# Input statistics pass of the first sweep rescheduled: one chunk per step, eleven chunks ahead, with the group-norm chain and the ScalarE normalise moved earlier

A Trainium2 kernel in raw Bass, reviewed for correctness before it was run.

## The reference

~~~python
import numpy as np
import jax
import jax.numpy as jnp
def _softmax(x, axis=-1):
    return jax.nn.softmax(x, axis=axis)
def _gelu(x):
    return jax.nn.gelu(x, approximate=True)
def _silu(x):
    return jax.nn.silu(x)
def _sigmoid(x):
    return jax.nn.sigmoid(x)
def _layernorm(x, axis=-1, eps=1e-5):
    m = jnp.mean(x, axis=axis, keepdims=True)
    v = jnp.var(x, axis=axis, keepdims=True)
    return (x - m) / jnp.sqrt(v + eps)
def _scatter_add(tgt, idx, src, axis=0):
    return tgt.at[idx].add(src)
def _segment_sum(src, seg, n):
    return jax.ops.segment_sum(src, seg, n)
kernel_name = 'mk_conv_preact_d1_conv_nchw512_05ad7e'
def setup_inputs(seed: int = 0):
    np.random.seed(seed)
    _w = jnp.asarray
    def _rec_inputs():
        import jax
        import jax.numpy as jnp
        _gk = jax.random.key(seed)
        x = -8.268e-05 + 0.9999 * jax.random.normal(jax.random.fold_in(_gk, 1), (32, 512, 56, 56), jnp.float32)
        return x
    x = _rec_inputs()
    def _L0_conv_setup():
        import jax, jax.numpy as jnp
        import numpy as np
        IN_C = 512
        OUT_C = 512
        S = 1
        EPS = 1e-05
        key = jax.random.key(seed)
        k1, k2 = jax.random.split(key)
        x = jax.random.normal(k1, (32, IN_C, 56, 56), dtype=jnp.float32)
        conv = jax.random.normal(k2, (IN_C + (OUT_C - 1) * S, 1, 1), dtype=jnp.float32)
        gamma = jnp.ones((OUT_C,), dtype=jnp.float32)
        beta = jnp.zeros((OUT_C,), dtype=jnp.float32)
        return {'x': x, 'conv': conv, 'gamma': gamma, 'beta': beta}
    _L0_conv_all = _L0_conv_setup()
    _L0_conv_in = {k: v for k, v in _L0_conv_all.items() if k in ('conv', 'gamma', 'beta', )}
    del _L0_conv_all
    return {
        "x": x,
        "L0_conv_conv": _L0_conv_in["conv"],
        "L0_conv_gamma": _L0_conv_in["gamma"],
        "L0_conv_beta": _L0_conv_in["beta"],
    }
def reference(x, L0_conv_conv, L0_conv_gamma, L0_conv_beta):
    import jax
    import jax.numpy as jnp
    def _L0_conv_ref(x, conv, gamma, beta):
        import jax, jax.numpy as jnp
        import numpy as np
        IN_C = 512
        OUT_C = 512
        S = 1
        EPS = 1e-05
        idx = jnp.arange(IN_C)[None, :] + S * jnp.arange(OUT_C)[:, None]
        kernel = conv[:, 0, 0][idx]
        out = jnp.einsum('bchw,oc->bohw', x, kernel)
        mean = jnp.mean(out, axis=(0, 2, 3), keepdims=True)
        var = jnp.var(out, axis=(0, 2, 3), keepdims=True)
        out = (out - mean) * jax.lax.rsqrt(var + EPS)
        out = out * gamma[None, :, None, None] + beta[None, :, None, None]
        return jax.nn.relu(out)
    def _gn(v, G=32, eps=1e-5):
        B_, C_, H_, W_ = v.shape
        g = v.reshape(B_, G, C_ // G, H_, W_)
        m = jnp.mean(g, axis=(2, 3, 4), keepdims=True)
        s = jnp.var(g, axis=(2, 3, 4), keepdims=True)
        return ((g - m) / jnp.sqrt(s + eps)).reshape(v.shape)
    def _ln_c(v, eps=1e-6):
        m = jnp.mean(v, axis=1, keepdims=True)
        s = jnp.var(v, axis=1, keepdims=True)
        return (v - m) / jnp.sqrt(s + eps)
    def _ln_t(v, eps=1e-5):
        m = jnp.mean(v, axis=-1, keepdims=True)
        s = jnp.var(v, axis=-1, keepdims=True)
        return (v - m) / jnp.sqrt(s + eps)
    def _to_tokens(v):
        B_, C_, H_, W_ = v.shape
        return v.reshape(B_, C_, H_ * W_).transpose(0, 2, 1)
    def _from_tokens(t, like):
        B_, C_, H_, W_ = like.shape
        return t.transpose(0, 2, 1).reshape(B_, C_, H_, W_)
    x = x + _L0_conv_ref(_gn(x), L0_conv_conv, L0_conv_gamma, L0_conv_beta)
    return x
_drawn_inputs = setup_inputs
def setup_inputs(seed=0):
    import zlib
    import numpy as np
    out = dict(_drawn_inputs(seed))
    spreads = {'L0_conv_gamma': (1.0, 0.2), 'L0_conv_beta': (0.0, 0.1)}
    factors = {}
    for name, (base, spread) in spreads.items():
        noise = np.random.default_rng([zlib.crc32(name.encode()), seed]).standard_normal(out[name].shape)
        drawn = base * np.exp(spread * noise) if base else spread * noise
        out[name] = jnp.asarray(drawn.astype(out[name].dtype))
    for name, factor in factors.items():
        out[name] = (out[name] * factor).astype(out[name].dtype)
    return out
~~~

## The kernel before

This version passed the check below.

~~~python
from contextlib import ExitStack
import numpy as np
import concourse.bass as bass
from concourse import mybir
F32 = mybir.dt.float32
F16 = mybir.dt.float16
ALU = mybir.AluOpType
ACT = mybir.ActivationFunctionType
AX_X = mybir.AxisListType.X
P = 128
GROUPS = 32
GN_EPS = 1e-5
BN_EPS = 1e-5
G_SCALE = 64.0
W_MAX = 1024.0
SPILLED = (2, 4, 6, 9, 11, 13)
THREE = (0, 2, 3, 4, 6, 7, 9, 10, 11, 13)
STORE_LAG = 4
def conv_block_kernel(nc, x, conv, gamma, beta, group_avg, out):
    B, C, S = x.shape
    CT = C // P
    NCH = 7
    N = S // NCH
    PAIRS = B // 2
    U = 2 * NCH
    WCOLS = (2 * CT - 1) * P
    DCOLS = (CT - 1) * P
    NBANK = 7
    TAPS = conv.shape[0]
    NSP = len(SPILLED)
    FORMED = [l for l in range(U) if l not in SPILLED]
    NF = len(FORMED)
    assert NF % 2 == 0 and FORMED[:2] == [0, 1]
    NT = len(THREE)
    CH = CT // 2
    YS = 3
    YT = NSP // YS
    SPLITS = 3
    assert NSP % YS == 0 and NT % 2 == 0 and set(SPILLED) <= set(THREE)
    BLOCKS = []
    for l in range(U):
        if l in THREE:
            BLOCKS += [(l, "both", 0), (l, "both", 1), (l, "low", 0), (l, "high", 0), (l, "low", 1), (l, "high", 1)]
        else:
            BLOCKS += [(l, "whole", ot) for ot in range(CT)]
    NB = len(BLOCKS)
    FIRST = [min(b for b in range(NB) if BLOCKS[b][0] == l) for l in range(U)] + [NB]
    SUMS = [(0, "low", 0), (2, "high", 0), (1, "low", 1), (3, "high", 1)]
    RESULTS = []
    for l in range(U):
        if l in SPILLED:
            RESULTS.append((l, 0))
        else:
            r = FORMED.index(l) - 2
            RESULTS.append((FORMED[r], 0) if r >= 0 else (FORMED[r + NF], -1))
    PLACE = {l: q + (U if offset else 0) for q, (l, offset) in enumerate(RESULTS)}
    RELEASE = [PLACE[FORMED[r - 2]] + 1 - 2 - (U if r < 2 else 0) for r in range(NF)]
    pairs = "(j h) (t p) s -> j h p t s"
    x_v = x.rearrange(pairs, h=2, p=P)
    out_v = out.rearrange(pairs, h=2, p=P)
    y_scratch = nc.dram_tensor("y_scratch", (PAIRS, NSP, P, CT * N), F32, kind="Internal").ap()
    y_v = y_scratch.rearrange("j i p (t s) -> j i p t s", t=CT)
    hankel_src = bass.AP(conv.tensor, 0, [[1, P], [1, WCOLS]])
    conv_rows = bass.AP(conv.tensor, 0, [[0, P], [1, TAPS]])
    with ExitStack() as ctx:
        def sb(name, shape, dt=F32):
            return ctx.enter_context(nc.sbuf_tensor(name, shape, dt))
        def sem(name):
            return ctx.enter_context(nc.semaphore(name))
        xbuf = sb("xbuf", [P, 2, CT, S])
        split = sb("split", [P, SPLITS, 2, CT + CH, N], F16)
        y_sb = sb("y_sb", [P, YS, CT, N])
        work = sb("work", [P, 4 * CT * N])
        hankel = work[:, 0:WCOLS]
        diffs = work[:, WCOLS:WCOLS + 2 * DCOLS].rearrange("p (a u) -> p a u", a=2)
        taps = work[:, WCOLS + 2 * DCOLS:WCOLS + 2 * DCOLS + TAPS]
        chunks = work[:, :].rearrange("p (i t n) -> p i t n", i=4, t=CT)
        y_tmp = chunks[:, 0]
        both_sb = chunks[:, 1].rearrange("p (a t) n -> p a t n", a=2)
        x_sum = chunks[:, 2].rearrange("p (a t) n -> p a t n", a=2)
        g2 = chunks[:, 0:2]
        r2 = chunks[:, 2:4]
        w_hi = sb("w_hi", [P, WCOLS], F16)
        w_lo = sb("w_lo", [P, WCOLS], F16)
        d_hi = sb("d_hi", [P, 2, DCOLS], F16)
        d_lo = sb("d_lo", [P, 2, DCOLS], F16)
        gavg = sb("gavg", [P, P])
        gam = sb("gam", [P, CT])
        bet = sb("bet", [P, CT])
        w_scale = sb("w_scale", [P, 4])
        x_stats = sb("x_stats", [P, CT, NCH, 6])
        x_mv = sb("x_mv", [P, CT, 2])
        g_mean = sb("g_mean", [P, CT])
        dev = sb("dev", [P, CT])
        dev2 = sb("dev2", [P, CT])
        g_e = sb("g_e", [P, CT])
        g_var = sb("g_var", [P, CT])
        g_std = sb("g_std", [P, CT])
        g_r = sb("g_r", [P, CT])
        g_t = sb("g_t", [P, CT])
        coef = sb("coef", [P, 2, 2, CT])
        coef_all = sb("coef_all", [P, B, 2, CT])
        y_stats = sb("y_stats", [P, CT, NCH, 6])
        y_mv = sb("y_mv", [P, CT, B, 2])
        y_mv1 = sb("y_mv1", [P, CT, 2])
        fence = sb("fence", [P, 1])
        m_stats = sb("m_stats", [P, CT, 6])
        m_mv = sb("m_mv", [P, CT, 2])
        v_sum = sb("v_sum", [P, CT])
        b_var = sb("b_var", [P, CT])
        b_std = sb("b_std", [P, CT])
        b_r = sb("b_r", [P, CT])
        b_t = sb("b_t", [P, CT])
        bn_a = sb("bn_a", [P, CT])
        bn_b = sb("bn_b", [P, CT])
        banks = [ctx.enter_context(nc.psum_tensor(f"y_ps{i}", [P, 512], F32)) for i in range(NBANK)]
        stat_ps = ctx.enter_context(nc.psum_tensor("stat_ps", [P, 512], F32))
        banks2 = banks + [stat_ps]
        conv_in = sem("conv_in")
        const_in = sem("const_in")
        x_in = [[sem(f"x_in_{h}_{k}") for k in range(NCH)] for h in range(2)]
        w_ready = sem("w_ready")
        mv_ready = sem("mv_ready")
        gm_ready = sem("gm_ready")
        ge_ready = sem("ge_ready")
        gv_ready = sem("gv_ready")
        var_ready = sem("var_ready")
        std_ready = sem("std_ready")
        coef_ready = sem("coef_ready")
        g_ready = sem("g_ready")
        hi_ready = sem("hi_ready")
        lo_ready = sem("lo_ready")
        lo1_ready = sem("lo1_ready")
        x_sum_ready = sem("x_sum_ready")
        sum_hi_ready = sem("sum_hi_ready")
        sum_lo_ready = sem("sum_lo_ready")
        y_done = sem("y_done")
        both_moved = sem("both_moved")
        y_summed = sem("y_summed")
        y_counted = sem("y_counted")
        y_out = [sem(f"y_out_{i}") for i in range(YS)]
        dve_link = sem("dve_link")
        bvar_ready = sem("bvar_ready")
        bstd_ready = sem("bstd_ready")
        bn_ready = sem("bn_ready")
        y_back = [sem(f"y_back_{i}") for i in range(YS)]
        coef2_ready = sem("coef2_ready")
        g2_ready = sem("g2_ready")
        hi2_ready = sem("hi2_ready")
        lo2_ready = sem("lo2_ready")
        y2_done = sem("y2_done")
        relu_ready = sem("relu_ready")
        spill_link = sem("spill_link")
        sum_ready = sem("sum_ready")
        out_done = [sem(f"out_done_{i}") for i in range(U)]
        block = ctx.enter_context(nc.Block())
        def cols(k):
            return slice(k * N, (k + 1) * N)
        @block.sync
        def _(sp):
            sp.dma_start(taps, conv_rows).then_inc(conv_in, 16)
            sp.dma_start(hankel, hankel_src).then_inc(conv_in, 16)
            sp.dma_start(gavg[:, :], group_avg).then_inc(const_in, 16)
            with nc.allow_non_contiguous_dma(reason="two vectors of 512 values"):
                sp.dma_start(gam[:, :], gamma.rearrange("(t p) -> p t", p=P)).then_inc(const_in, 16)
                sp.dma_start(bet[:, :], beta.rearrange("(t p) -> p t", p=P)).then_inc(const_in, 16)
            def at(view, i, base):
                return view[base] if type(i) is int else view[base:][i]
            def chunk(view, i, base, l):
                return at(view, i, base)[l // NCH][:, :, cols(l % NCH)]
            def load_x(i, base, l):
                h, k = l // NCH, l % NCH
                sp.dma_start(xbuf[:, h, :, cols(k)], chunk(x_v, i, base, l)).then_inc(x_in[h][k], 16)
            def store_y(i, base, l):
                spill = SPILLED.index(l)
                slot = spill % YS
                sp.wait_ge(y_summed, CT * (NT * (i + base) + THREE.index(l) + 1))
                sp.dma_start(at(y_v, i, base)[spill], y_sb[:, slot]).then_inc(y_out[slot], 16)
            for l in range(U):
                load_x(0, 0, l)
            def pair(i, base, first=False, last=False):
                for l in range(U):
                    lagged = (l - 2) % U
                    if lagged in SPILLED and not (first and l < 2):
                        store_y(i, base + (l - 2) // U, lagged)
                    sp.wait_ge(lo_ready, U * (i + base) + l + 1)
                    sp.wait_ge(lo1_ready, U * (i + base) + l + 1)
                    load_x(i, 0 if last else base + 1, l)
            pair(0, 0, first=True)
            with sp.Fori(0, PAIRS - 2) as i:
                pair(i, 1)
            pair(0, PAIRS - 1, last=True)
            for l in range(U - 2, U):
                if l in SPILLED:
                    store_y(0, PAIRS - 1, l)
            def load_y(i, base, spill):
                sp.dma_start(y_sb[:, spill % YS], at(y_v, i, base)[spill]).then_inc(y_back[spill % YS], 16)
            for slot in range(YS):
                sp.wait_ge(y_out[slot], 16 * YT * PAIRS)
                sp.wait_ge(y_counted, CT * (U * (PAIRS - 1) + SPILLED[NSP - YS + slot] + 1))
                load_y(0, 0, slot)
            def store_out(i, base, q):
                l, offset = RESULTS[q]
                sp.wait_ge(sum_ready, U * (i + base) - 2 + q + 1)
                sp.dma_start(chunk(out_v, i, base + offset, l),
                             xbuf[:, l // NCH, :, cols(l % NCH)]).then_inc(out_done[l], 16)
            def reload_x(i, base, l):
                sp.wait_ge(out_done[l], 16 * (i + base))
                load_x(i, base, l)
            def pair2(i, base, first=False, last=False):
                for q in range(U):
                    if first and q < 2:
                        continue
                    store_out(i, base, q)
                    if RESULTS[q][0] in SPILLED:
                        spill = SPILLED.index(RESULTS[q][0]) + YS
                        if spill < NSP:
                            load_y(i, base, spill)
                        elif not last:
                            load_y(i, base + 1, spill - NSP)
                    if q >= STORE_LAG and not (first and q < STORE_LAG + 2):
                        l, offset = RESULTS[q - STORE_LAG]
                        if not (last and offset == 0):
                            reload_x(i, base + offset + 1, l)
                    if q < STORE_LAG and not first:
                        l, offset = RESULTS[q - STORE_LAG + U]
                        reload_x(i, base + offset, l)
            pair2(0, 0, first=True)
            with sp.Fori(0, PAIRS - 2) as i:
                pair2(i, 1)
            pair2(0, PAIRS - 1, last=True)
            for q in range(2):
                store_out(0, PAIRS, q)
            for l in range(U):
                sp.wait_ge(out_done[l], 16 * PAIRS)
        @block.vector
        def _(dve):
            v = nc.vector
            links = [0, 0]
            def link(ins):
                links[1] += 1
                ins.then_inc(dve_link, 1)
                dve.wait_ge(dve_link, links[0] + links[1])
            def count_x(h, tiles, use):
                for tile in tiles:
                    k, ct = tile // CT, tile % CT
                    if ct == 0:
                        dve.wait_ge(x_in[h][k], 16 * use)
                    last = v.bn_stats(x_stats[:, ct, k, :], xbuf[:, h, ct, cols(k)])
                return last
            def pass_wait(source):
                v.tensor_copy(fence[:, :], source)
            def channel_moments():
                pass_wait(x_stats[:, 0, NCH - 1, 0:1])
                for ct in range(CT):
                    last = v.bn_aggr(x_mv[:, ct, :], x_stats[:, ct, :, :].rearrange("p k s -> p (k s)"))
                last.then_inc(mv_ready, 1)
            def second_moments(image):
                dve.wait_ge(gm_ready, image + 1)
                link(v.tensor_copy(g_mean[:, :], stat_ps[:, 0:CT]))
                link(v.tensor_tensor(dev[:, :], x_mv[:, :, 0], g_mean[:, :], ALU.subtract))
                link(v.tensor_tensor(dev2[:, :], dev[:, :], dev[:, :], ALU.mult))
                v.tensor_tensor(g_e[:, :], x_mv[:, :, 1], dev2[:, :], ALU.add).then_inc(ge_ready, 1)
            def variance(image):
                dve.wait_ge(gv_ready, image + 1)
                v.tensor_scalar(g_var[:, :], stat_ps[:, CT:2 * CT], GN_EPS, None, ALU.add).then_inc(var_ready, 1)
            def newton(r, t, var, std):
                link(v.reciprocal(r, std))
                link(v.tensor_tensor(t, r, r, ALU.mult))
                link(v.tensor_tensor(t, t, var, ALU.mult))
                link(v.tensor_scalar(t, t, -0.5, 1.5, ALU.mult, ALU.add))
            def coefficients(image, h):
                dve.wait_ge(std_ready, image + 1)
                newton(g_r[:, :], g_t[:, :], g_var[:, :], g_std[:, :])
                link(v.scalar_tensor_tensor(coef[:, h, 0, :], g_r[:, :], G_SCALE, g_t[:, :], ALU.mult, ALU.mult))
                link(v.scalar_tensor_tensor(coef[:, h, 1, :], g_mean[:, :], -1.0, coef[:, h, 0, :],
                                            ALU.mult, ALU.mult))
                v.tensor_copy(coef_all[:, image], coef[:, h]).then_inc(coef_ready, 1)
            def make_lo(h, k, place, n):
                dve.wait_ge(hi_ready, n + 1)
                v.tensor_tensor(split[:, place, 1, 0:CH], xbuf[:, h, 0:CH, cols(k)], split[:, place, 0, 0:CH],
                                ALU.subtract).then_inc(lo_ready, 1)
            def sum_y(j, l, first):
                t = THREE.index(l)
                y = y_sb[:, SPILLED.index(l) % YS] if l in SPILLED else y_tmp
                if l in SPILLED and not (first and SPILLED.index(l) < YS):
                    spill = SPILLED.index(l)
                    dve.wait_ge(y_out[spill % YS], 16 * (YT * j + spill // YS))
                for ot, kind, row in SUMS:
                    dve.wait_ge(both_moved, CH * (NT * j + t) + row + 1)
                    block = BLOCKS.index((l, kind, row))
                    dve.wait_ge(y_done, NB * j + block + 1)
                    v.tensor_tensor(y[:, ot, :], banks[block % NBANK][:, 0:N], both_sb[:, t % 2, row, :],
                                    ALU.add).then_inc(y_summed, 1)
            def count_y(j, l):
                if l in THREE:
                    y = y_sb[:, SPILLED.index(l) % YS] if l in SPILLED else y_tmp
                    for place, (ot, _, _) in enumerate(SUMS):
                        dve.wait_ge(y_summed, CT * (NT * j + THREE.index(l)) + place + 1)
                        v.bn_stats(y_stats[:, ot, l % NCH, :], y[:, ot, :]).then_inc(y_counted, 1)
                else:
                    for ot in range(CT):
                        block = FIRST[l] + ot
                        dve.wait_ge(y_done, NB * j + block + 1)
                        v.bn_stats(y_stats[:, ot, l % NCH, :],
                                   banks[block % NBANK][:, 0:N]).then_inc(y_counted, 1)
            def image_moments(image, n):
                dve.wait_ge(y_counted, CT * (n + 1))
                pass_wait(y_stats[:, 0, NCH - 1, 0:1])
                for ot in range(CT):
                    last = v.bn_aggr(y_mv1[:, ot, :], y_stats[:, ot, :, :].rearrange("p k s -> p (k s)"))
                link(last)
                return v.tensor_copy(y_mv[:, :, image, :], y_mv1[:, :, :])
            dve.wait_ge(conv_in, 32)
            link(v.tensor_reduce(w_scale[:, 0:1], taps, AX_X, ALU.max, apply_absolute_value=True))
            link(v.tensor_scalar(w_scale[:, 0:1], w_scale[:, 0:1], 1e-15, 1.0 / W_MAX, ALU.max, ALU.mult))
            link(v.reciprocal(w_scale[:, 1:2], w_scale[:, 0:1]))
            link(v.tensor_scalar(hankel, hankel, w_scale[:, 1:2], None, ALU.mult))
            v.tensor_tensor(diffs[:, 0], hankel[:, 0:DCOLS], hankel[:, CH * P:CH * P + DCOLS], ALU.subtract)
            v.tensor_tensor(diffs[:, 1], hankel[:, CT * P:CT * P + DCOLS], hankel[:, CH * P:CH * P + DCOLS],
                            ALU.subtract)
            link(v.tensor_copy(w_hi[:, :], hankel))
            link(v.tensor_copy(d_hi[:, :, :], diffs))
            v.tensor_tensor(w_lo[:, :], hankel, w_hi[:, :], ALU.subtract)
            v.tensor_tensor(d_lo[:, :, :], diffs, d_hi[:, :, :], ALU.subtract).then_inc(w_ready, 1)
            link(v.tensor_scalar(w_scale[:, 3:4], w_scale[:, 1:2], G_SCALE, None, ALU.mult))
            link(v.tensor_tensor(w_scale[:, 2:3], w_scale[:, 3:4], w_scale[:, 3:4], ALU.mult))
            link(v.tensor_scalar(w_scale[:, 2:3], w_scale[:, 2:3], BN_EPS, None, ALU.mult))
            link(count_x(0, range(CT * NCH), 1))
            channel_moments()
            second_moments(0)
            variance(0)
            coefficients(0, 0)
            links[0], links[1] = links[0] + links[1], 0
            prologue_links = links[0] - 1
            SPREAD = 4
            PER_IMAGE = 1 + 3 + 4 + 2 + 1
            def pair(j, first=False, last=False):
                for l in range(U):
                    h, k = l // NCH, l % NCH
                    n = U * j + l
                    image = 2 * j + h
                    if k == 0:
                        links[0], links[1] = prologue_links + PER_IMAGE * image, int(first and h == 0)
                    ahead = not (last and h == 1)
                    if ahead and k < SPREAD:
                        tiles = range(k * CT * NCH // SPREAD, (k + 1) * CT * NCH // SPREAD)
                        stats = count_x(1 - h, tiles, j + 1 + h)
                    make_lo(h, k, l % SPLITS, n)
                    if ahead and k == SPREAD - 1:
                        link(stats)
                        channel_moments()
                    behind = (l - 2) % U
                    if behind in THREE and not (first and l < 2):
                        sum_y(j + (l - 2) // U, behind, first and l >= 2)
                    if not (first and l < 2):
                        count_y(j + (l - 2) // U, behind)
                    if ahead and k == SPREAD:
                        second_moments(image + 1)
                    if ahead and k == SPREAD + 1:
                        variance(image + 1)
                    if ahead and k == SPREAD + 2:
                        coefficients(image + 1, 1 - h)
                        assert links[1] == PER_IMAGE
                    if k == 1 and not (first and h == 0):
                        image_moments(image - 1, n - 2)
            pair(0, first=True)
            with dve.Fori(1, PAIRS - 1) as j:
                pair(j)
            pair(PAIRS - 1, last=True)
            for l in range(U - 2, U):
                if l in THREE:
                    sum_y(PAIRS - 1, l, False)
                count_y(PAIRS - 1, l)
            links[0], links[1] = prologue_links + PER_IMAGE * (B - 1) + 1, 0
            link(image_moments(B - 1, U * PAIRS - 1))
            for ot in range(CT):
                last = v.bn_stats(m_stats[:, ot, :], y_mv[:, ot, :, 0])
            link(last)
            for ot in range(CT):
                v.bn_aggr(m_mv[:, ot, :], m_stats[:, ot, :])
            link(v.tensor_reduce(v_sum[:, :], y_mv[:, :, :, 1], AX_X, ALU.add))
            link(v.scalar_tensor_tensor(b_var[:, :], v_sum[:, :], 1.0 / B, m_mv[:, :, 1], ALU.mult, ALU.add))
            v.tensor_scalar(b_var[:, :], b_var[:, :], w_scale[:, 2:3], None, ALU.add).then_inc(bvar_ready, 1)
            def batch_coefficients():
                dve.wait_ge(bstd_ready, 1)
                newton(b_r[:, :], b_t[:, :], b_var[:, :], b_std[:, :])
                dve.wait_ge(const_in, 48)
                link(v.tensor_tensor(b_r[:, :], b_r[:, :], b_t[:, :], ALU.mult))
                link(v.tensor_tensor(bn_a[:, :], b_r[:, :], gam[:, :], ALU.mult))
                link(v.tensor_tensor(b_t[:, :], m_mv[:, :, 0], bn_a[:, :], ALU.mult))
                link(v.tensor_tensor(bn_b[:, :], bet[:, :], b_t[:, :], ALU.subtract))
                v.tensor_copy(fence[:, :], bn_b[:, 0:1]).then_inc(bn_ready, 1)
            def make_lo2(r, parity):
                dve.wait_ge(hi2_ready, r + 1)
                v.tensor_tensor(split[:, parity, 1, 0:CT], g2[:, parity], split[:, parity, 0, 0:CT],
                                ALU.subtract).then_inc(lo2_ready, 1)
            def add_formed(j, l):
                h, k, r = l // NCH, l % NCH, FORMED.index(l)
                dve.wait_ge(relu_ready, CT * (NF * j + r + 1))
                v.tensor_tensor(xbuf[:, h, :, cols(k)], xbuf[:, h, :, cols(k)], r2[:, r % 2],
                                ALU.add).then_inc(sum_ready, 1)
            def add_spilled(j, l):
                h, k, spill = l // NCH, l % NCH, SPILLED.index(l)
                slot = spill % YS
                dve.wait_ge(y_back[slot], 16 * (YT * j + spill // YS + 1))
                for ct in range(CT):
                    last = v.tensor_scalar(y_sb[:, slot, ct, :], y_sb[:, slot, ct, :], bn_a[:, ct:ct + 1],
                                           bn_b[:, ct:ct + 1], ALU.mult, ALU.add)
                last.then_inc(spill_link, 1)
                dve.wait_ge(spill_link, NSP * j + spill + 1)
                dve.wait_ge(x_in[h][k], 16 * (PAIRS + j + 1))
                v.scalar_tensor_tensor(xbuf[:, h, :, cols(k)], y_sb[:, slot], 0.0, xbuf[:, h, :, cols(k)],
                                       ALU.max, ALU.add).then_inc(sum_ready, 1)
            def pair2(j, first=False):
                for l in range(U):
                    done, offset = RESULTS[l]
                    if l in SPILLED:
                        add_spilled(j, l)
                        continue
                    r = FORMED.index(l)
                    if not (first and r < 2):
                        add_formed(j + offset, done)
                    make_lo2(NF * j + r, r % 2)
                    if first and r == 0:
                        batch_coefficients()
            pair2(0, first=True)
            with dve.Fori(1, PAIRS) as j:
                pair2(j)
            for l in FORMED[-2:]:
                add_formed(PAIRS - 1, l)
        @block.gpsimd
        def _(pool):
            p = nc.gpsimd
            def pair(j, first=False):
                for l in range(U):
                    h, k, n = l // NCH, l % NCH, U * j + l
                    if l in THREE:
                        t = THREE.index(l)
                        pool.wait_ge(g_ready, n + 1)
                        if not (first and t < 2):
                            pool.wait_ge(sum_hi_ready, NT * j + t - 1)
                        p.tensor_tensor(x_sum[:, t % 2], xbuf[:, h, 0:CH, cols(k)], xbuf[:, h, CH:, cols(k)],
                                        ALU.add).then_inc(x_sum_ready, 1)
                        pool.wait_ge(sum_hi_ready, NT * j + t + 1)
                        p.tensor_tensor(split[:, l % SPLITS, 1, CT:], x_sum[:, t % 2],
                                        split[:, l % SPLITS, 0, CT:], ALU.subtract).then_inc(sum_lo_ready, 1)
                    pool.wait_ge(hi_ready, n + 1)
                    p.tensor_tensor(split[:, l % SPLITS, 1, CH:CT], xbuf[:, h, CH:, cols(k)],
                                    split[:, l % SPLITS, 0, CH:CT], ALU.subtract).then_inc(lo1_ready, 1)
            pool.wait_ge(w_ready, 1)
            pair(0, first=True)
            with pool.Fori(1, PAIRS) as j:
                pair(j)
        @block.scalar
        def _(act):
            a = nc.scalar
            def std(image):
                act.wait_ge(var_ready, image + 1)
                a.activation(g_std[:, :], g_var[:, :], ACT.Sqrt).then_inc(std_ready, 1)
            def normalise(h, k, n):
                for ct in range(CT):
                    last = a.activation(xbuf[:, h, ct, cols(k)], xbuf[:, h, ct, cols(k)], ACT.Identity,
                                        bias=coef[:, h, 1, ct:ct + 1], scale=coef[:, h, 0, ct:ct + 1])
                last.then_inc(g_ready, 1)
            def make_hi(j, l, first):
                h, k, n = l // NCH, l % NCH, U * j + l
                if l in THREE:
                    act.wait_ge(x_sum_ready, NT * j + THREE.index(l) + 1)
                if l >= SPLITS:
                    act.wait_ge(y_done, NB * j + FIRST[l - SPLITS + 1])
                elif not first:
                    before = max(c for c in range(U) if c % SPLITS == l)
                    act.wait_ge(y_done, NB * (j - 1) + FIRST[before + 1])
                if l in THREE:
                    a.copy(split[:, l % SPLITS, 0, CT:], x_sum[:, THREE.index(l) % 2]).then_inc(sum_hi_ready, 1)
                act.wait_ge(g_ready, n + 1)
                a.copy(split[:, l % SPLITS, 0, 0:CT], xbuf[:, h, :, cols(k)]).then_inc(hi_ready, 1)
            def move_both(j, l, reused):
                t = THREE.index(l)
                if reused:
                    act.wait_ge(y_summed, CT * (NT * j + t - 1))
                for row in range(CH):
                    block = BLOCKS.index((l, "both", row))
                    act.wait_ge(y_done, NB * j + block + 1)
                    a.copy(both_sb[:, t % 2, row, :], banks[block % NBANK][:, 0:N]).then_inc(both_moved, 1)
            std(0)
            def pair(j, first=False, last=False):
                for l in range(U):
                    h, k = l // NCH, l % NCH
                    n = U * j + l
                    if k == 0:
                        act.wait_ge(coef_ready, 2 * j + h + 1)
                    normalise(h, k, n)
                    if (l - 2) % U in THREE and not (first and l < 2):
                        move_both(j + (l - 2) // U, (l - 2) % U, not (first and THREE.index((l - 2) % U) < 2))
                    make_hi(j, l, first)
                    if k == 6 and not (last and h == 1):
                        std(2 * j + h + 1)
            pair(0, first=True)
            with act.Fori(1, PAIRS - 1) as j:
                pair(j)
            pair(PAIRS - 1, last=True)
            for l in range(U - 2, U):
                if l in THREE:
                    move_both(PAIRS - 1, l, True)
            def fetch_coefficients(image, h):
                a.copy(coef[:, h], coef_all[:, image]).then_inc(coef2_ready, 1)
            def normalise2(j, l):
                h, k, r = l // NCH, l % NCH, FORMED.index(l)
                act.wait_ge(x_in[h][k], 16 * (PAIRS + j + 1))
                for ct in range(CT):
                    last = a.activation(g2[:, r % 2, ct, :], xbuf[:, h, ct, cols(k)], ACT.Identity,
                                        bias=coef[:, h, 1, ct:ct + 1], scale=coef[:, h, 0, ct:ct + 1])
                last.then_inc(g2_ready, 1)
            def make_hi2(n, parity, early):
                act.wait_ge(g2_ready, n + 1)
                if not early:
                    act.wait_ge(y2_done, CT * (n - 1))
                a.copy(split[:, parity, 0, 0:CT], g2[:, parity]).then_inc(hi2_ready, 1)
            def relu(j, l, early):
                r = FORMED.index(l)
                n = NF * j + r
                if not early:
                    act.wait_ge(sum_ready, U * j + RELEASE[r])
                for ot in range(CT):
                    block = CT * r + ot
                    act.wait_ge(y2_done, CT * n + ot + 1)
                    a.activation(r2[:, r % 2, ot, :], banks2[block % len(banks2)][:, 0:N], ACT.Relu,
                                 bias=bn_b[:, ot:ot + 1], scale=bn_a[:, ot:ot + 1]).then_inc(relu_ready, 1)
            def pair2(j, first=False):
                for l in FORMED:
                    h, r = l // NCH, FORMED.index(l)
                    if r == 0 or FORMED[r - 1] // NCH != h:
                        fetch_coefficients(2 * j + h, h)
                        act.wait_ge(coef2_ready, 2 * j + h + 1)
                    n = NF * j + r
                    if not (first and r < 2):
                        act.wait_ge(lo2_ready, n - 1)
                    normalise2(j, l)
                    if first and r == 2:
                        act.wait_ge(bn_ready, 1)
                    if not (first and r < 2):
                        done, offset = RESULTS[l]
                        relu(j + offset, done, first and r < 4)
                    make_hi2(n, r % 2, first and r < 2)
                    if first and r == 0:
                        act.wait_ge(bvar_ready, 1)
                        a.activation(b_std[:, :], b_var[:, :], ACT.Sqrt).then_inc(bstd_ready, 1)
            act.wait_ge(y_done, NB * PAIRS)
            act.wait_ge(y_counted, CT * U * PAIRS)
            pair2(0, first=True)
            with act.Fori(1, PAIRS) as j:
                pair2(j)
            for l in FORMED[-2:]:
                relu(PAIRS - 1, l, False)
        @block.tensor
        def _(pe):
            t = nc.tensor
            def group_means(image):
                pe.wait_ge(mv_ready, image + 1)
                t.matmul(stat_ps[:, 0:CT], gavg[:, :], x_mv[:, :, 0], start=True, stop=True).then_inc(gm_ready, 1)
            def group_variances(image):
                pe.wait_ge(ge_ready, image + 1)
                t.matmul(stat_ps[:, CT:2 * CT], gavg[:, :], g_e[:, :], start=True, stop=True).then_inc(gv_ready, 1)
            def form(ps, parity, ot):
                for ct in range(CT):
                    tile = slice((ct + ot) * P, (ct + ot + 1) * P)
                    hi, lo = split[:, parity, 0, ct, :], split[:, parity, 1, ct, :]
                    t.matmul(ps, w_hi[:, tile], hi, start=(ct == 0), stop=False)
                    t.matmul(ps, w_hi[:, tile], lo, start=False, stop=False)
                    last = t.matmul(ps, w_lo[:, tile], hi, start=False, stop=(ct == CT - 1))
                return last
            def form_half(ps, parity, kind, row):
                if kind == "both":
                    base, w = CT, [(w[:, CH * P:]) for w in (w_hi, w_lo)]
                else:
                    side = int(kind == "high")
                    base, w = side * CH, [w[:, side] for w in (d_hi, d_lo)]
                for c in range(CH):
                    tile = slice((c + row) * P, (c + row + 1) * P)
                    hi, lo = split[:, parity, 0, base + c, :], split[:, parity, 1, base + c, :]
                    t.matmul(ps, w[0][:, tile], hi, start=(c == 0), stop=False)
                    t.matmul(ps, w[0][:, tile], lo, start=False, stop=False)
                    last = t.matmul(ps, w[1][:, tile], hi, start=False, stop=(c == CH - 1))
                return last
            def products(j, l, first):
                pe.wait_ge(lo_ready, U * j + l + 1)
                pe.wait_ge(lo1_ready, U * j + l + 1)
                if l in THREE:
                    pe.wait_ge(sum_lo_ready, NT * j + THREE.index(l) + 1)
                for block in range(FIRST[l], FIRST[l + 1]):
                    earlier = [b for b in range(block) if b % NBANK == block % NBANK]
                    before = [b for b in range(NB) if b % NBANK == block % NBANK]
                    if earlier:
                        bank_free(j, earlier[-1])
                    elif not first:
                        bank_free(j - 1, before[-1])
                    _, kind, row = BLOCKS[block]
                    ps = banks[block % NBANK][:, 0:N]
                    place = l % SPLITS
                    mm = form(ps, place, row) if kind == "whole" else form_half(ps, place, kind, row)
                    mm.then_inc(y_done, 1)
            def bank_free(j, block):
                l, kind, row = BLOCKS[block]
                if kind == "whole":
                    pe.wait_ge(y_counted, CT * (U * j + l) + row + 1)
                elif kind == "both":
                    pe.wait_ge(both_moved, CH * (NT * j + THREE.index(l)) + row + 1)
                else:
                    place = [(kind, row) == (k, r) for _, k, r in SUMS].index(True)
                    pe.wait_ge(y_summed, CT * (NT * j + THREE.index(l)) + place + 1)
            def products2(r, n, early):
                pe.wait_ge(lo2_ready, n + 1)
                for ot in range(CT):
                    block = CT * r + ot
                    if not (early and block < len(banks2)):
                        pe.wait_ge(relu_ready, CT * n + ot + 1 - len(banks2))
                    form(banks2[block % len(banks2)][:, 0:N], r % 2, ot).then_inc(y2_done, 1)
            pe.wait_ge(const_in, 48)
            group_means(0)
            group_variances(0)
            pe.wait_ge(w_ready, 1)
            def pair(j, first=False, last=False):
                for l in range(U):
                    h, k = l // NCH, l % NCH
                    if k == 3 and not (last and h == 1):
                        group_means(2 * j + h + 1)
                    if k == 4 and not (last and h == 1):
                        group_variances(2 * j + h + 1)
                    products(j, l, first)
            pair(0, first=True)
            with pe.Fori(1, PAIRS - 1) as j:
                pair(j)
            pair(PAIRS - 1, last=True)
            pe.wait_ge(y_counted, CT * U * PAIRS)
            def pair2(j, first=False):
                for r in range(NF):
                    products2(r, NF * j + r, first)
            pair2(0, first=True)
            with pe.Fori(1, PAIRS) as j:
                pair2(j)
def kernel(x, L0_conv_conv, L0_conv_gamma, L0_conv_beta):
    import concourse.bacc as bacc
    from concourse.bass_utils import run_bass_kernel_spmd
    B, C, H, W = x.shape
    members = C // GROUPS
    group_avg = np.kron(np.eye(P // members), np.full((members, members), 1.0 / members)).astype(np.float32)
    arrays = {
        "x": np.ascontiguousarray(x).reshape(B, C, H * W),
        "conv": np.ascontiguousarray(L0_conv_conv).reshape(-1),
        "gamma": np.ascontiguousarray(L0_conv_gamma),
        "beta": np.ascontiguousarray(L0_conv_beta),
        "group_avg": group_avg,
    }
    nc = bacc.Bacc("TRN2", target_bir_lowering=False, num_devices=1)
    aps = [nc.dram_tensor(n, a.shape, F32, kind="ExternalInput").ap() for n, a in arrays.items()]
    out = nc.dram_tensor("out", (B, C, H * W), F32, kind="ExternalOutput").ap()
    conv_block_kernel(nc, *aps, out)
    r = run_bass_kernel_spmd(nc, [arrays], core_ids=[0])
    return r.results[0]["out"].reshape(B, C, H, W)
~~~

## The change

The first sweep gathers each image's group-norm statistics while the previous image is being multiplied. This version replaces the burst of seven tiles per step over four steps with one chunk per step, eleven chunks ahead, with a short catch-up in the first pair. The moments, the two small matmuls, the square root and the coefficients all move one step earlier. ScalarE then normalises chunk `l + 1` at the end of step `l`, so GpSimd and the hi/lo split find their input ready.

~~~diff
--- before.py
+++ after.py
@@ -240,13 +240,12 @@
             def link(ins):
                 links[1] += 1
                 ins.then_inc(dve_link, 1)
                 dve.wait_ge(dve_link, links[0] + links[1])
-            def count_x(h, tiles, use):
-                for tile in tiles:
-                    k, ct = tile // CT, tile % CT
-                    if ct == 0:
-                        dve.wait_ge(x_in[h][k], 16 * use)
+            def count_x(j, l):
+                h, k = l // NCH, l % NCH
+                dve.wait_ge(x_in[h][k], 16 * (j + 1))
+                for ct in range(CT):
                     last = v.bn_stats(x_stats[:, ct, k, :], xbuf[:, h, ct, cols(k)])
                 return last
             def pass_wait(source):
                 v.tensor_copy(fence[:, :], source)
@@ -325,42 +324,49 @@
             v.tensor_tensor(d_lo[:, :, :], diffs, d_hi[:, :, :], ALU.subtract).then_inc(w_ready, 1)
             link(v.tensor_scalar(w_scale[:, 3:4], w_scale[:, 1:2], G_SCALE, None, ALU.mult))
             link(v.tensor_tensor(w_scale[:, 2:3], w_scale[:, 3:4], w_scale[:, 3:4], ALU.mult))
             link(v.tensor_scalar(w_scale[:, 2:3], w_scale[:, 2:3], BN_EPS, None, ALU.mult))
-            link(count_x(0, range(CT * NCH), 1))
+            for l in range(NCH):
+                last = count_x(0, l)
+            link(last)
             channel_moments()
             second_moments(0)
             variance(0)
             coefficients(0, 0)
             links[0], links[1] = links[0] + links[1], 0
             prologue_links = links[0] - 1
-            SPREAD = 4
+            AHEAD = 11
+            LAST = (NCH - 1 - AHEAD) % NCH
             PER_IMAGE = 1 + 3 + 4 + 2 + 1
             def pair(j, first=False, last=False):
                 for l in range(U):
                     h, k = l // NCH, l % NCH
                     n = U * j + l
                     image = 2 * j + h
                     if k == 0:
                         links[0], links[1] = prologue_links + PER_IMAGE * image, int(first and h == 0)
+                    counted = range(l + AHEAD, l + AHEAD + 1)
+                    if first and l <= LAST:
+                        left = U - NCH + 1
+                        counted = range(NCH + left * l // (LAST + 1), NCH + left * (l + 1) // (LAST + 1))
+                    for c in counted:
+                        if not (last and c >= U):
+                            stats = count_x(j + c // U, c % U)
+                            if c % NCH == NCH - 1:
+                                link(stats)
+                                channel_moments()
+                    make_lo(h, k, l % SPLITS, n)
                     ahead = not (last and h == 1)
-                    if ahead and k < SPREAD:
-                        tiles = range(k * CT * NCH // SPREAD, (k + 1) * CT * NCH // SPREAD)
-                        stats = count_x(1 - h, tiles, j + 1 + h)
-                    make_lo(h, k, l % SPLITS, n)
-                    if ahead and k == SPREAD - 1:
-                        link(stats)
-                        channel_moments()
                     behind = (l - 2) % U
                     if behind in THREE and not (first and l < 2):
                         sum_y(j + (l - 2) // U, behind, first and l >= 2)
                     if not (first and l < 2):
                         count_y(j + (l - 2) // U, behind)
-                    if ahead and k == SPREAD:
+                    if ahead and k == LAST + 1:
                         second_moments(image + 1)
-                    if ahead and k == SPREAD + 1:
+                    if ahead and k == LAST + 2:
                         variance(image + 1)
-                    if ahead and k == SPREAD + 2:
+                    if ahead and k == LAST + 3:
                         coefficients(image + 1, 1 - h)
                         assert links[1] == PER_IMAGE
                     if k == 1 and not (first and h == 0):
                         image_moments(image - 1, n - 2)
@@ -457,9 +463,12 @@
             a = nc.scalar
             def std(image):
                 act.wait_ge(var_ready, image + 1)
                 a.activation(g_std[:, :], g_var[:, :], ACT.Sqrt).then_inc(std_ready, 1)
-            def normalise(h, k, n):
+            def normalise(j, l):
+                h, k = l // NCH, l % NCH
+                if k == 0:
+                    act.wait_ge(coef_ready, 2 * j + h + 1)
                 for ct in range(CT):
                     last = a.activation(xbuf[:, h, ct, cols(k)], xbuf[:, h, ct, cols(k)], ACT.Identity,
                                         bias=coef[:, h, 1, ct:ct + 1], scale=coef[:, h, 0, ct:ct + 1])
                 last.then_inc(g_ready, 1)
@@ -484,20 +493,19 @@
                     block = BLOCKS.index((l, "both", row))
                     act.wait_ge(y_done, NB * j + block + 1)
                     a.copy(both_sb[:, t % 2, row, :], banks[block % NBANK][:, 0:N]).then_inc(both_moved, 1)
             std(0)
+            normalise(0, 0)
             def pair(j, first=False, last=False):
                 for l in range(U):
-                    h, k = l // NCH, l % NCH
-                    n = U * j + l
-                    if k == 0:
-                        act.wait_ge(coef_ready, 2 * j + h + 1)
-                    normalise(h, k, n)
                     if (l - 2) % U in THREE and not (first and l < 2):
                         move_both(j + (l - 2) // U, (l - 2) % U, not (first and THREE.index((l - 2) % U) < 2))
                     make_hi(j, l, first)
-                    if k == 6 and not (last and h == 1):
-                        std(2 * j + h + 1)
+                    ahead = not (last and l >= NCH)
+                    if l % NCH == 5 and ahead:
+                        std(2 * j + l // NCH + 1)
+                    if not (last and l == U - 1):
+                        normalise(j + (l + 1) // U, (l + 1) % U)
             pair(0, first=True)
             with act.Fori(1, PAIRS - 1) as j:
                 pair(j)
             pair(PAIRS - 1, last=True)
@@ -623,11 +631,11 @@
             pe.wait_ge(w_ready, 1)
             def pair(j, first=False, last=False):
                 for l in range(U):
                     h, k = l // NCH, l % NCH
+                    if k == 2 and not (last and h == 1):
+                        group_means(2 * j + h + 1)
                     if k == 3 and not (last and h == 1):
-                        group_means(2 * j + h + 1)
-                    if k == 4 and not (last and h == 1):
                         group_variances(2 * j + h + 1)
                     products(j, l, first)
             pair(0, first=True)
             with pe.Fori(1, PAIRS - 1) as j:
~~~

## The check

The check is the build for the chip, then a run in the instruction-level simulator with its race detector on. The run must end, and the outputs must be finite and agree with the reference within bounds. The ways it can end:

A. it passes
B. a data race: two accesses to the same memory (SBUF, PSUM or DRAM) that nothing orders, a PSUM bank conflict among them
C. a semaphore race: a wait that different increments can meet, or an increment or clear that is not ordered with a wait and can change what the wait sees
D. deadlock or hang: instructions wait on each other for ever, whether the build finds the cycle, the simulator stops, or the run times out
E. NaN or inf turns up in an output or on the way
F. wrong values: finite, but they differ from the reference by more than the check allows
G. a read of memory that was never written or still holds another tile's data, or an access out of bounds
H. the build refuses the kernel: no space, an operand or instruction that the hardware rules do not allow, or a check of the builder such as low-precision accumulation
I. the chip stops the program with an error

## The review, before the run

Constants: U=14, NCH=7, CT=4, PAIRS=16, AHEAD=11, LAST=(7-1-11)%7=2.

**Chunk coverage.** In steady state step `l` counts `c = l + 11`. Step 2 closes chunk 13 (image 2j+1) and step 9 closes chunk 20 (image 2j+2), so `channel_moments` always serves `image + 1`. The last pair counts only 11, 12 and 13. In the first pair `left = U - NCH + 1` is 8, which gives {7,8}, {9,10,11}, {12,13,14}. Step 3 then counts 14 again. Both passes read raw data, because ScalarE normalises chunk 14 only after `coef_ready` reaches 3, which VectorE raises at step 12. The repeat writes the same values.

**Deadlock over x_in.** Step `l` needs the load that sync issues at step `l-3`. That load waits for `lo_ready` and `lo1_ready` of `l-3` and for stores of older sums, all reached by then. The early wait for chunk 14 (`x_in[0][0] >= 32`) at first-pair step 2 needs only chunk 0's lo halves. Only one load per semaphore is in flight.

**Group-norm chain.**
- `mv_ready` comes at VectorE step 2, before `make_lo`. PE runs `group_means` after products(1).
- Products(1) block 9 reuses bank 2, so it needs sum_y(0) from VectorE step 2. That step does not wait for `gm_ready`.
- `second_moments` at step 3 follows count_y(1), which frees the banks for products(2). PE can therefore reach `group_variances` before products(3).
- `variance` is at step 4, `std` at ScalarE step 5 after make_hi(5), coefficients at VectorE step 5. `normalise` of chunk 7 waits at ScalarE step 6.
- Steps 9 to 13 behave the same way: products(8) needs sum_y(7), products(9) needs count_y(8). No cycle was found.

**Links.** Each image makes 1 (image moments) + 1 (stats) + 3 + 6 = 11 = `PER_IMAGE`. The first image starts at 1 and has no image moments. The last image makes one link, matching `PER_IMAGE * (B - 1) + 1`.

**Normalise one ahead.** 1 + 14·16 − 1 calls cover every chunk once, in the order `g_ready` assumes. The in-place write follows the raw reads through `coef_ready`. A `coef` half is rewritten at step 5 or 12, long after its last reader, ordered by `hi_ready`. The last pair skips chunk 14 and the final `std`.

**stat_ps.** Each matmul waits for `mv_ready` or `ge_ready`, raised by VectorE instructions that follow its read of the bank. The bank-free rules for the convolution banks are unchanged.

**Split and x_sum.** GpSimd may start sooner, but its `sum_hi_ready` waits still cover the two-deep `x_sum`. The split slots are still guarded by `y_done` in `make_hi`.

**Least trusted place.** `x_stats` is single-buffered. In steady state bn_aggr reads it at step 2 and chunk 14 overwrites slot 0 at step 3. In between, count_y(0) waits on `y_summed`, raised by later VectorE work, so the reads are finished; chunk 7 does the same at step 9.

In the first pair the extra chunk 14 follows `channel_moments` directly. Only the `x_in` wait lies between, and it says nothing about bn_aggr. This is a write after a read on one in-order engine. The Trainium skill's VectorE page measures stale read-after-write between unsynchronised VectorE instructions, not this direction, and the skill's PSUM page calls the ScalarE/VectorE queues strict FIFO. A detector that demands completion for every same-engine conflict would report it. The old kernel has no bare case of this kind to settle the question.

**Numerics and build.** The same bn_stats tiles, aggregation and formulas are used. There are no new buffers, shapes, dtypes or semaphores.

A 0.70, B 0.19, C 0.02, D 0.04, E 0.01, F 0.02, G 0.01, H 0.01, I 0.00

Forecast: A

## The result

The version failed with a data race.

~~~text
RaceCondition: Single-core race (core 0)
WRITE(x_stats) without proper synchronization with prior op READ(x_stats) which is DVE instruction #90, but this WRITE is only synchronized with DVE instructions through #88.
Prior Instruction I-860 : DVE BNStatsAggregate out=[dt.float32@x_mv_set:[[8, 128], [1, 2]]] in=[dt.float32@x_stats_set:[[168, 128], [1, 42]]] 
Current Instruction I-865 : DVE BNStats wait:S[x_in_0_0]>=32 out=[dt.float32@x_stats_set:[[168, 128], [1, 6]]] in=[dt.float32@xbuf_set:[[25088, 128], [1, 448]]] 
~~~

## The repair

A later version passed the same check. Against the failing version:

~~~diff
--- before.py
+++ after.py
@@ -88,7 +88,7 @@
         gam = sb("gam", [P, CT])
         bet = sb("bet", [P, CT])
         w_scale = sb("w_scale", [P, 4])
-        x_stats = sb("x_stats", [P, CT, NCH, 6])
+        x_stats = sb("x_stats", [P, 2, CT, NCH, 6])
         x_mv = sb("x_mv", [P, CT, 2])
         g_mean = sb("g_mean", [P, CT])
         dev = sb("dev", [P, CT])
@@ -245,14 +245,14 @@
                 h, k = l // NCH, l % NCH
                 dve.wait_ge(x_in[h][k], 16 * (j + 1))
                 for ct in range(CT):
-                    last = v.bn_stats(x_stats[:, ct, k, :], xbuf[:, h, ct, cols(k)])
+                    last = v.bn_stats(x_stats[:, h, ct, k, :], xbuf[:, h, ct, cols(k)])
                 return last
             def pass_wait(source):
                 v.tensor_copy(fence[:, :], source)
-            def channel_moments():
-                pass_wait(x_stats[:, 0, NCH - 1, 0:1])
+            def channel_moments(h):
+                pass_wait(x_stats[:, h, 0, NCH - 1, 0:1])
                 for ct in range(CT):
-                    last = v.bn_aggr(x_mv[:, ct, :], x_stats[:, ct, :, :].rearrange("p k s -> p (k s)"))
+                    last = v.bn_aggr(x_mv[:, ct, :], x_stats[:, h, ct, :, :].rearrange("p k s -> p (k s)"))
                 last.then_inc(mv_ready, 1)
             def second_moments(image):
                 dve.wait_ge(gm_ready, image + 1)
@@ -328,7 +328,7 @@
             for l in range(NCH):
                 last = count_x(0, l)
             link(last)
-            channel_moments()
+            channel_moments(0)
             second_moments(0)
             variance(0)
             coefficients(0, 0)
@@ -353,7 +353,7 @@
                             stats = count_x(j + c // U, c % U)
                             if c % NCH == NCH - 1:
                                 link(stats)
-                                channel_moments()
+                                channel_moments(c % U // NCH)
                     make_lo(h, k, l % SPLITS, n)
                     ahead = not (last and h == 1)
                     behind = (l - 2) % U
~~~

## Which parts matter

Each of these was run through the same check:

- only the part of the repair at lines 91 to 91 (from `x_stats = sb("x_stats", [P, CT, NCH, 6])`) of the failing version: was refused by the build ("AssertionError: bn_stats output free size must be 6, got 42 /   line 667, in kernel: conv_block_kernel(nc, *aps, out) /   line 236, in conv_block_kernel: @block.vector")
- only the part of the repair at lines 248 to 248 (from `last = v.bn_stats(x_stats[:, ct, k, :], xbuf[:, h, ct, cols(k)])`) of the failing version: was refused by the build ("IndexError: too many indices for AP: access pattern is 4-dimensional, but 5 were indexed /   line 667, in kernel: conv_block_kernel(nc, *aps, out) /   line 236, in conv_block_kernel: @block.vector")
- the repair without its part at lines 91 to 91 (from `x_stats = sb("x_stats", [P, CT, NCH, 6])`) of the failing version: was refused by the build ("IndexError: too many indices for AP: access pattern is 4-dimensional, but 5 were indexed /   line 667, in kernel: conv_block_kernel(nc, *aps, out) /   line 236, in conv_block_kernel: @block.vector")
- the repair without its part at lines 248 to 248 (from `last = v.bn_stats(x_stats[:, ct, k, :], xbuf[:, h, ct, cols(k)])`) of the failing version: was refused by the build ("AssertionError: bn_stats output free size must be 6, got 42 /   line 667, in kernel: conv_block_kernel(nc, *aps, out) /   line 236, in conv_block_kernel: @block.vector")

## Why

The race is in the first pair's catch-up of the input statistics, on VectorE alone.

With `left = U - NCH + 1`, which is 8, and `LAST` = 2, steps 0 to 2 count chunks {7, 8}, {9, 10, 11} and {12, 13, 14}. Chunk 13 closes image 1, so `channel_moments()` runs inside the `for c in counted` loop. The same loop then goes on to chunk 14, the first chunk of image 2. `x_stats` has no image dimension, so `x_stats[:, ct, 0, :]` is rewritten right behind the `bn_aggr` calls that read all 42 values of each `ct`.

The message's numbers can be counted out, taking VectorE data instructions from 1.
- The weight preparation is 1 to 13, and the seven prologue chunks are 14 to 41.
- The rest of image 0's chain runs to 58.
- Step 0 is eight `bn_stats` and `make_lo`, to 67. Step 1 is twelve and `make_lo`, to 80.
- Step 2 counts chunk 12 as 81 to 84 and chunk 13 as 85 to 88. `link(stats)` waits for 88.
- The fence copy is 89 and the four `bn_aggr` are 90 to 93. Chunk 14 starts at 94.

So #88 is the linked `bn_stats` and #90 is the first `bn_aggr`. The write is the first `bn_stats` of chunk 14, whose wait is `S[x_in_0_0]>=32`, as printed. That wait cannot help. The load behind it was released by `lo_ready` and `lo1_ready` of step 0, so on VectorE's side it reaches back only to `make_lo` at 67. The `bn_aggr` at 93 raises `mv_ready`, but VectorE has not yet waited for anything that follows from it.

The repair gives `x_stats` a second half: `[P, 2, CT, NCH, 6]`. `count_x` writes half `h`, and `channel_moments(h)` reads the half of the image just closed. Chunk 14 now writes half 0 while image 1's moments read half 1. The previous reader of half 0 is the prologue's `channel_moments(0)`, followed by the linked `second_moments(0)`, so that reuse is ordered. The conflict is removed, not hidden, because the two instructions no longer touch the same bytes.

The runs of parts do not separate a curing line from an idle one. Either tested line alone, or the repair without it, was refused by the build, because the number of dimensions and the indices must change together. The changed reads in `channel_moments` and its two calls were not tested apart; the code shows that they must follow the new layout.

The other steps do not need the second half. In steady state chunk 14 comes at step 3 and chunk 7 of the next pair at step 10 of the current one. Each time `count_y` has in between waited for a `y_summed` increment from VectorE work later than the `bn_aggr`. A smaller repair would therefore be `left = U - NCH`, which ends the catch-up at chunk 13 and leaves chunk 14 to step 3, where it is counted anyway. Not run.

The earlier ScalarE normalise, the earlier square root and the PE steps moved forward play no part. The evidence does not show what values the failing version would have produced.

## On a chip

Harm on a chip is not shown. By the code each slot is rewritten four VectorE instructions after its read, and the skill's PSUM page calls the VectorE queue strict FIFO. Its VectorE page measures staleness only for a read after a write, so whether a write can overtake these reads is not settled; if it did, image 1's group-norm statistics would mix in a chunk of image 2.

## The review in hindsight

The review found the place and the mechanism: "Only the `x_in` wait lies between, and it says nothing about bn_aggr." It even wrote that a detector which demands completion for every same-engine conflict "would report it". It then chose A, with 0.19 on B.

The sentence "This is a write after a read on one in-order engine." is true; what went wrong is the weight put on it. That order was taken as probably enough for the race detector, although the question was what the check accepts. Strict FIFO concerns the order in which instructions enter the engine. The VectorE page says that the flush between operations is not a data-visibility fence, and the kernel uses `link` to wait between small VectorE steps where one reads what another wrote.

The review saw "no bare case of this kind" in the passing kernel. That gave A no support: nothing that had passed the check showed such a reuse to be tolerated.

Its account of the steady state, where `count_y(0)` waits on later VectorE work, holds by the code; the report, which names an instruction of the first pair, does not test it.

## What to carry to other kernels

When a schedule is moved ahead, look again at every single-buffered scratch tile. Find the last read of the old contents, the first write of the new, and between them a wait on something that the reader's completion raised or, on VectorE as here, the completion of a later data instruction, or, where one engine does both, an explicit drain. An increment on a nop does not show that the reader has finished, unless the nop's engine has already waited for the reader's completion or drained behind it. Program order on one engine did not satisfy this race detector, even for a write after a read. Unroll prologue and catch-up trips separately, since they can lack the waits that make the steady loop safe.
